# A change to a kernel

A Trainium2 kernel in Tile for eight cores. Each change is traced through the code before it is run; then its result is given, and at the end why.

## The inputs

From the reference program:

~~~python
kernel_name = 'mk_adj_resnorm_d1_adj_r2_c4870f'
_drawn_inputs = setup_float32
def setup_float32(seed: int=0):
    np.random.seed(seed)
    _w = jnp.asarray
    def _rec_inputs():
        import jax
        import jax.numpy as jnp
        _gk = jax.random.key(0)
        x = -0.001547 + 1.001 * jax.random.normal(jax.random.fold_in(_gk, 1), (1354, 64), jnp.float32)
        _w = (1.0 + jnp.arange(1354, dtype=jnp.float32)) ** (-0.5)
        _w = _w / _w.mean()
        _pij = jnp.clip(0.0118168 * _w[:, None] * _w[None, :], 0.0, 1.0)
        _a = jax.random.uniform(jax.random.fold_in(_gk, 2), (1354, 1354)) < _pij
        _a = jnp.logical_or(_a, jnp.eye(1354, dtype=bool))
        _af = _a.astype(jnp.float32)
        _af = _af * jax.random.uniform(jax.random.fold_in(_gk, 3), (1354, 1354), jnp.float32, 0.05, 1)
        adj = _af
        return (x, adj)
    x, adj = _rec_inputs()
    def _L0_gnn_setup():
        import jax, jax.numpy as jnp
        import numpy as np
        def _laplacian(A):
            d = jnp.sum(A, axis=-1)
            dinv = 1.0 / jnp.sqrt(d)
            return A * dinv[:, None] * dinv[None, :]
        def _poly(A, theta):
            t = jax.nn.sigmoid(theta)
            N = A.shape[-1]
            P = jnp.eye(N, dtype=A.dtype)
            seg = P
            for i in range(theta.shape[0]):
                seg = seg @ A
                P = P + seg * t[i]
            return P
        key = jax.random.key(0)
        k1, k2, k3, k4 = jax.random.split(key, 4)
        N, DIN, DOUT, K_CHEB = (2048, 64, 64, 2)
        return {'x': jax.random.normal(k1, (N, DIN), dtype=jnp.float32), 'A': jax.random.uniform(k2, (N, N), dtype=jnp.float32), 'theta': jax.random.normal(k3, (K_CHEB,), dtype=jnp.float32), 'W': jax.random.normal(k4, (DOUT, DIN), dtype=jnp.float32) / np.float32(np.sqrt(DIN)), 'b': jnp.zeros((DOUT,), dtype=jnp.float32), 'k': 4}
    _L0_gnn_all = _L0_gnn_setup()
    _L0_gnn_in = {k: v for k, v in _L0_gnn_all.items() if k in ('theta', 'W', 'b')}
    del _L0_gnn_all
    return {'x': x, 'adj': adj, 'L0_gnn_theta': _L0_gnn_in['theta'], 'L0_gnn_W': _L0_gnn_in['W'], 'L0_gnn_b': _L0_gnn_in['b']}
def setup_float32(seed=0):
    import zlib
    import numpy as np
    out = dict(_drawn_inputs(seed))
    spreads = {'L0_gnn_b': (0.0, 0.1)}
    factors = {'L0_gnn_theta': 64.0}
    for name, (base, spread) in spreads.items():
        noise = np.random.default_rng([zlib.crc32(name.encode()), seed]).standard_normal(out[name].shape)
        drawn = base * np.exp(spread * noise) if base else spread * noise
        out[name] = jnp.asarray(drawn.astype(out[name].dtype))
    for name, factor in factors.items():
        out[name] = (out[name] * factor).astype(out[name].dtype)
    return out
def setup_inputs():
    return {k: jnp.asarray(v).astype(jnp.bfloat16) for k, v in setup_float32(0).items()}
~~~

## The kernel

This version passes the check below.

~~~python
import numpy as np
import concourse.bass as bass
from concourse import mybir
BF = mybir.dt.bfloat16
F32 = mybir.dt.float32
ALU = mybir.AluOpType
ACTF = mybir.ActivationFunctionType
ET = mybir.EngineType
N = 1354
R = 176
NT = 11
NB = 11
HB = (80, 96)
HO = (0, 80)
def bank(b):
    return (b // 2, b % 2) if b < 8 else ((4, 0), (5, 0), (4, 1))[b - 8]
def col(t):
    return 2 * t if t < 5 else 2 * (t - 5) + 1
CH = [(0, 256), (256, 512), (512, 768), (768, 1024), (1024, 1280), (1280, N)]
def input_shard_spec():
    return {}
def kernel(tc, ins, outs):
    nc = tc.nc
    x, A, theta, W, bias, out = (
        ins["x"], ins["adj"], ins["L0_gnn_theta"], ins["L0_gnn_W"], ins["L0_gnn_b"], outs[0],
    )
    G8 = [list(range(8))]
    sync = mybir.DependencyInfo(mybir.DependencyClass.Sync, mybir.DependencyReason.DATA)
    tab = np.zeros((8, 128, 16), np.float32)
    for r in range(8):
        for m in range(16):
            tab[r, 16 * r + m, m] = 1.0
    tabd = nc.inline_tensor(tab.reshape(1024, 16), name="rank_rows")
    pid = nc.sync.partition_id()
    apid = nc.scalar.partition_id()
    with tc.sbuf_pool(name="sb", bufs=1) as sb, tc.psum_pool(name="ps", bufs=2) as pp, tc.psum_pool(name="pT", bufs=1) as pT:
        def ps(shape, dt=F32):
            return pp.tile(shape, dt, tag="ps", name="ps")
        def st(shape, dt, name):
            return sb.tile(shape, dt, name=name)
        Aa = st([128, NT, N], BF, "Aa")
        own = st([96, 2, 8 * R], BF, "own")
        AT = st([128, NT, R], BF, "AT")
        L = st([128, NT, R], BF, "L")
        E = st([128, 16], F32, "E")
        junk = st([96, 2, N], BF, "junk")
        ident = st([128, 128], BF, "ident")
        idf = st([128, 128], F32, "idf")
        zz = st([128, 2 * R], BF, "zz")
        xj = st([128, 10, 64], BF, "xj")
        xl = st([74, 64], BF, "xl")
        xT = st([64, NB, 128], BF, "xT")
        wm = st([64, 1], F32, "wm")
        xW = st([128, NB, 64], BF, "xW")
        Wt = st([64, 64], BF, "Wt")
        WT = st([64, 64], BF, "WT")
        xo = st([96, 2, 64], BF, "xo")
        bb = st([96, 64], BF, "bb")
        xb = st([96, 2, 64], F32, "xb")
        xbm = st([96, 2], F32, "xbm")
        th = st([128, 2], BF, "th")
        tt = st([128, 2], F32, "tt")
        eps = st([96, 1], F32, "eps")
        warm = st([96, 1], F32, "warm")
        sg = [st([128, 2, R], BF, f"sg{i}") for i in range(2)]
        Gh = [st([128, 2, R], BF, f"Gh{i}") for i in range(2)]
        xWh = st([128, 3, 64], BF, "xWh")
        Gt = [st([128, 2, R], F32, f"G{i}") for i in range(6)]
        St = [st([128, 2, R], BF, f"S{i}") for i in range(6)]
        dk = st([128, 12], F32, "dk")
        sel = st([36, 12], BF, "sel")
        dinv = st([128, 12], F32, "dinv")
        lk = st([128, 12], F32, "lk")
        dt0 = st([128, 12], F32, "dt0")
        u0 = st([128, 12, 2], BF, "u0")
        yk = st([128, 24], F32, "yk")
        ys = st([128, 12], F32, "ys")
        u = st([128, 12], F32, "u")
        u1 = st([128, 12, 2], BF, "u1")
        yo = st([96, 4], F32, "yo")
        wo = st([96, 2], F32, "wo")
        res = st([96, 2, 64], BF, "res")
        every = st([88, 16, 64], BF, "every")
        dp = st([96, 2, 2], F32, "dp")
        dsum = st([96, 2], F32, "dsum")
        sdo = st([96, 2], F32, "sdo")
        co = st([96, 2], F32, "co")
        cj = st([128, 12], F32, "cj")
        e = st([128, 12], F32, "e")
        ic3 = st([128, 3, 12], BF, "ic3")
        icS = st([36, 128], BF, "icS")
        icT = st([36, 12, 128], BF, "icT")
        t8 = st([96, 2, 8], F32, "t8")
        top = st([96, 2, 6, 8], F32, "top")
        with tc.collective(replica_groups=G8, shared_outs=[dk[:], yk[:], cj[:], every[:]], sems=5) as cc, \
                tc.manual_schedule(engines={ET.PE, ET.Activation, ET.DVE, ET.SP, ET.Pool}):
            s_d, s_y, s_w, s_o, s_p = cc.sems
            nc.vector.memset(eps[:], 1e-5)
            nc.scalar.dma_start(out=th[:], in_=theta[:].partition_broadcast(128))
            nc.scalar.activation(warm[:], eps[:], ACTF.Sigmoid)
            def own_rows(dst, src, eng1, r1):
                v = src[0:1280, :].rearrange("(b m) j -> b m j", m=128)
                ra = nc.s_assert_within(pid * 16 + 1280 - ((pid + 3) >> 3) * 48, 0, 1344,
                                        skip_runtime_bounds_check_because="16 * rank + 1280, 48 less from rank 5 on")
                rb = nc.s_assert_within((pid & 3) * 16 + 1290, 0, 1348,
                                        skip_runtime_bounds_check_because="16 * (rank mod 4) + 1290")
                nc.sync.dma_start(out=dst[0:80, 0], in_=v[0:5, bass.ds(pid * 16, 16), :])
                eng1.dma_start(out=dst[0:80, 1], in_=v[5:10, bass.ds(r1 * 16, 16), :])
                nc.sync.dma_start(out=dst[80:90, 1], in_=src[bass.ds(ra, 10), :])
                nc.sync.dma_start(out=dst[90:96, 1], in_=src[bass.ds(rb, 6), :])
            def load_chunk(i, after=None, part=None):
                c0, c1 = CH[i]
                d = []
                if part != 1:
                    d.append(nc.sync.dma_start(out=Aa[:, 0:10, c0:c1], in_=A[0:1280, c0:c1].rearrange("(t p) j -> p t j", p=128)))
                if part != 0:
                    d.append(nc.sync.dma_start(out=Aa[0:74, 10, c0:c1], in_=A[1280:N, c0:c1]))
                if after is not None:
                    tc.add_manual_dep(d[0].ins, after.ins.name, sync,
                                      reason="exchanges go ahead of the rows in the DMA queue")
            own_rows(own[:, :, 0:N], A, nc.scalar, apid)
            nc.sync.dma_start(out=xj[:], in_=x[0:1280, :].rearrange("(p b) f -> p b f", b=10))
            load_chunk(0)
            nc.sync.dma_start(out=E[:], in_=tabd[bass.ds(pid * 128, 128), :])
            nc.gpsimd.memset(ident[:], 0.0)
            nc.gpsimd.affine_select(out=ident[:], in_=ident[:], compare_op=ALU.not_equal, fill=1.0, base=0,
                                    pattern=[[-1, 128]], channel_multiplier=1)
            nc.gpsimd.memset(sel[:], 0.0)
            for z in range(3):
                nc.gpsimd.affine_select(out=sel[:], in_=sel[:], compare_op=ALU.not_equal, fill=1.0, base=-12 * z,
                                        pattern=[[-1, 12]], channel_multiplier=1)
            nc.vector.memset(zz[:], 0.0)
            nc.vector.memset(own[:, :, N:8 * R], 0.0)
            nc.vector.memset(Gt[4][:, 1, :], 0.0)
            nc.vector.memset(dp[:], 0.5)
            nc.vector.memset(top[:], 0.0)
            nc.vector.memset(t8[:], 0.0)
            nc.vector.tensor_copy(idf[:], ident[:])
            nc.scalar.activation(tt[:], th[:], ACTF.Sigmoid)
            nc.scalar.activation(warm[:], eps[:], ACTF.Abs_reciprocal_sqrt)
            scr = pT.tile([128, 2, R], F32, tag="T5", name="scr")
            Tb = [pT.tile([128, 2, R], F32, tag=f"T{i}", name="T") for i in range(5)]
            def t_zero(c):
                w = 2 if c < 5 else 1
                nc.tensor.matmul(Tb[c][:, 0:w, :], zz[:, 0:128], zz[:, 0:w * R], start=True, stop=False, skip_group_check=True)
            nc.tensor.matmul(scr[:], zz[:, 0:128], zz[:], start=True, stop=True, skip_group_check=True)
            for c in (0, 1, 2, 3, 4, 0, 1, 2, 3, 4):
                t_zero(c)
            SPL = 830
            for h in range(2):
                m = HB[h]
                nc.vector.tensor_scalar(junk[0:m, h, 0:SPL], own[0:m, h, 0:SPL], 1.0, 0.0, ALU.mult, ALU.add,
                                        accum_out=dp[0:m, h, 0:1])
                nc.scalar.activation(junk[0:m, h, SPL:N], own[0:m, h, SPL:N], ACTF.Copy, accum_out=dp[0:m, h, 1:2])
            di = nc.vector.tensor_tensor(dsum[:], dp[:, :, 0], dp[:, :, 1], ALU.add)
            own_pat = "R (b s) f -> S (R s) (b f)"
            inc = cc.remote_dma_broadcast_einops(dk[:], dsum[:], remote_sem=s_d, repeat=own_pat, sizes={"s": 16, "b": 6})
            cc.wait_inc(s_d, inc, acquire=[dk[:]])
            def own_t(h, pa, ts):
                m = HB[h]
                for k, t in enumerate(ts):
                    nc.tensor.transpose(pa[:, k, 0:m], own[0:m, h, 128 * t:128 * t + 128], ident[0:m, 0:m])
            pa0 = ps([128, NT, 80], BF)
            own_t(0, pa0, range(11))
            pa1 = ps([128, 10, 96], BF)
            own_t(1, pa1, range(10))
            pa2 = scr[:, 1, 0:48].bitcast(BF).unsqueeze(1)
            own_t(1, pa2, [10])
            nc.vector.tensor_copy(AT[:, :, 0:80], pa0[:])
            nc.scalar.copy(AT[:, 5:10, 80:R], pa1[:, 5:10])
            nc.vector.tensor_copy(AT[:, 0:5, 80:R], pa1[:, 0:5])
            nc.vector.tensor_copy(AT[:, 10, 80:R], pa2[:, 0, :])
            load_chunk(1, di)
            nc.sync.dma_start(out=xl[:], in_=x[1280:N, :])
            nc.sync.dma_start(out=Wt[:], in_=W[:, :])
            xTv = xT[:, 0:10, :].rearrange("d b p -> d (b p)").rearrange("d (p b) -> d b p", b=10)
            pxs = [ps([64, 6, 128], BF)]
            for b in range(6):
                nc.tensor.transpose(pxs[0][:, b, :], xj[:, b, :], ident[:])
            t_zero(1)
            t_zero(1)
            pxs.append(ps([64, 6, 128], BF))
            for b in range(6, 10):
                nc.tensor.transpose(pxs[1][:, b - 6, :], xj[:, b, :], ident[:])
            t_zero(1)
            t_zero(1)
            def t_init(c):
                if c < 4:
                    nc.scalar.activation(Tb[c][:], AT[:, 2 * c:2 * c + 2, :], ACTF.Copy, scale=tt[:, 0:1])
                elif c == 4:
                    nc.scalar.activation(Tb[c][:], AT[:, 8:11:2, :], ACTF.Copy, scale=tt[:, 0:1])
                else:
                    nc.scalar.activation(Tb[c][:, 0], AT[:, 9, :], ACTF.Copy, scale=tt[:, 0:1])
            def t_diag(b):
                n = 128 if b < 10 else 74
                c, o = bank(b)
                v = Tb[c][0:n, o, 16 * b:16 * b + 16]
                nc.vector.scalar_tensor_tensor(v, E[0:n], dk[0:n, col(b):col(b) + 1], v, ALU.mult, ALU.add)
            nc.scalar.activation(u0[:, :, 0], dk[:], ACTF.Abs_reciprocal_sqrt)
            nc.scalar.activation(dinv[:], dk[:], ACTF.Abs_reciprocal_sqrt)
            t_init(0)
            nc.vector.reciprocal(lk[:], dk[:])
            nc.vector.tensor_tensor(u0[:, :, 1], dinv[:], u0[:, :, 0], ALU.subtract)
            nc.vector.tensor_scalar(lk[:], lk[:], tt[:, 1:2], None, ALU.mult)
            def scale_rows(eng, t):
                k = lk[:, col(t):col(t) + 1]
                if eng is nc.scalar:
                    nc.scalar.activation(L[:, t, :], AT[:, t, :], ACTF.Copy, scale=k)
                else:
                    eng.tensor_scalar(L[:, t, :], AT[:, t, :], k, None, ALU.mult)
            for t in (0, 1, 2, 3, 4, 6, 7, 8):
                scale_rows(nc.vector, t)
            for t in (9, 10):
                scale_rows(nc.gpsimd, t)
            scale_rows(nc.scalar, 5)
            def matvec(pv, v):
                for h in range(2):
                    for t in range(NT):
                        nc.tensor.matmul(pv[0:HB[h], h, :], AT[:, t, HO[h]:HO[h] + HB[h]], v[:, col(t), :],
                                         start=(t == 0), stop=(t == NT - 1), skip_group_check=True)
            py = scr[0:96, 0, 0:4]
            matvec(py.rearrange("p (h z) -> p h z", z=2), u0)
            yi = nc.scalar.copy(yo[:], py)
            inc = cc.remote_dma_broadcast_einops(yk[:], yo[:], remote_sem=s_y, repeat=own_pat, sizes={"s": 16, "b": 6})
            cc.wait_inc(s_y, inc, acquire=[yk[:]])
            load_chunk(2, yi)
            own_rows(xo, x, nc.sync, pid)
            nc.sync.dma_start(out=bb[:], in_=bias[:].partition_broadcast(96))
            t_init(1)
            nc.vector.tensor_scalar(dt0[:], dinv[:], tt[:, 0:1], None, ALU.mult)
            nc.scalar.activation(sdo[:], dsum[:], ACTF.Abs_reciprocal_sqrt)
            nc.vector.tensor_tensor(sdo[:], sdo[:], dsum[:], ALU.mult)
            nc.scalar.copy(xTv[:, 0:6], pxs[0][:])
            def block(b, ts=range(NT)):
                c, o = bank(b)
                n = 128 if b < 10 else 74
                for t in ts:
                    k = 128 if t < 10 else 74
                    nc.tensor.matmul(Tb[c][0:n, o, :], Aa[0:k, t, 128 * b:128 * b + n], L[0:k, t, :],
                                     start=False, stop=(t == NT - 1), skip_group_check=True)
            block(0)
            block(1)
            ykv = yk[:].rearrange("p (c z) -> p c z", z=2)
            nc.vector.tensor_tensor(ys[:], ykv[:, :, 0], ykv[:, :, 1], ALU.add)
            nc.vector.tensor_tensor(ys[:], ys[:], lk[:], ALU.mult)
            nc.vector.tensor_tensor(u1[:, :, 0], ys[:], dt0[:], ALU.add)
            nc.vector.tensor_tensor(u[:], ys[:], dt0[:], ALU.add)
            nc.vector.tensor_tensor(u1[:, :, 1], u[:], u1[:, :, 0], ALU.subtract)
            nc.tensor.transpose(pxs[1][:, 4, 0:74], xl[:], ident[0:74, 0:74])
            nc.scalar.copy(xTv[:, 6:10], pxs[1][:, 0:4])
            nc.scalar.copy(xT[:, 10, 0:74], pxs[1][:, 4, 0:74])
            pz = scr[0:96, 0, 8:12].rearrange("p (h z) -> p h z", z=2)
            matvec(pz, u1)
            for b in range(4):
                t_diag(b)
            nc.vector.tensor_reduce(wo[:], pz, mybir.AxisListType.X, ALU.add)
            for h in range(2):
                nc.vector.scalar_tensor_tensor(wo[:, h:h + 1], wo[:, h:h + 1], sdo[:, h:h + 1], dsum[:, h:h + 1],
                                               ALU.mult, ALU.add)
            ci = nc.scalar.activation(co[:], wo[:], ACTF.Abs_reciprocal_sqrt)
            inc = cc.remote_dma_broadcast_einops(cj[:], co[:], remote_sem=s_w, repeat=own_pat, sizes={"s": 16, "b": 6})
            cc.wait_inc(s_w, inc, acquire=[cj[:]])
            load_chunk(3, ci)
            load_chunk(4)
            load_chunk(5)
            t_init(2)
            t_init(3)
            t_init(4)
            pw = ps([64, 64], BF)
            nc.tensor.transpose(pw[:], Wt[:], ident[0:64, 0:64])
            nc.vector.tensor_reduce(wm[:], pw[:], mybir.AxisListType.X, ALU.add)
            nc.vector.tensor_scalar(wm[:], wm[:], 1.0 / 64, None, ALU.mult)
            nc.vector.tensor_scalar(WT[:], pw[:], wm[:], None, ALU.subtract)
            for b in (4, 5, 6, 7, 8, 10):
                t_diag(b)
            block(2)
            block(3)
            Tb.append(pT.tile([128, 2, R], F32, tag="T5", name="T"))
            t_zero(5)
            nc.vector.reciprocal(e[:], cj[:])
            nc.vector.tensor_scalar(e[:], e[:], -0.5, None, ALU.mult)
            nc.vector.tensor_copy(ic3[:, 0], e[:])
            nc.vector.tensor_copy(ic3[:, 2], e[:])
            nc.vector.tensor_tensor(ic3[:, 1], e[:], ic3[:, 0], ALU.subtract)
            def xw(g):
                bs = range(0, 6) if g == 0 else range(6, NB)
                px = ps([128, 6, 64], F32)
                for b in bs:
                    n = 128 if b < 10 else 74
                    nc.tensor.matmul(px[0:n, b - bs[0], :], xT[:, b, 0:n], WT[:], start=True, stop=True,
                                     skip_group_check=True)
                if g == 0:
                    nc.scalar.copy(xW[:, 0:6, :], px[:])
                else:
                    nc.scalar.copy(xW[:, 6:10, :], px[:, 0:4])
                    nc.scalar.copy(xW[0:74, 10, :], px[0:74, 4])
            def icvec():
                pi = ps([36, 128], BF)
                nc.tensor.transpose(pi[:], ic3[:].rearrange("p z c -> p (z c)"), ident[:])
                nc.scalar.copy(icS[:], pi[:])
                nc.gpsimd.tensor_tensor(icT[:], icS[:].unsqueeze(1).to_broadcast([36, 12, 128]),
                                        sel[:].unsqueeze(2).to_broadcast([36, 12, 128]), ALU.mult)
            def evac(bs):
                for b in bs:
                    c, o = bank(b)
                    n = 128 if b < 10 else 74
                    nc.scalar.activation(Gt[c][0:n, o, :], Tb[c][0:n, o, :], ACTF.Copy, scale=cj[0:n, col(b):col(b) + 1])
            def tmax(bs, slot):
                w = 128 * len(bs) if slot is not None else 82
                pn = ps([96, 2, w])
                if slot is None:
                    for h in range(2):
                        nc.vector.max(pn[:, h, 74:82], top[:, h].rearrange("p c e -> p (c e)"))
                for h in range(2):
                    for k, b in enumerate(bs):
                        c, o = bank(b)
                        n = 128 if b < 10 else 74
                        nc.tensor.transpose(pn[0:HB[h], h, 128 * k:128 * k + n], Gt[c][0:n, o, HO[h]:HO[h] + HB[h]],
                                            idf[0:n, 0:n])
                for h in range(2):
                    nc.vector.max(top[0:HB[h], h, slot, :] if slot is not None else t8[0:HB[h], h, :], pn[0:HB[h], h, 0:w])
            def centre_own():
                for h in range(2):
                    m = HB[h]
                    nc.vector.tensor_tensor(xb[0:m, h], xo[0:m, h], bb[0:m], ALU.add)
                    nc.vector.tensor_reduce(xbm[0:m, h:h + 1], xb[0:m, h], mybir.AxisListType.X, ALU.add)
                    nc.gpsimd.tensor_scalar(xbm[0:m, h:h + 1], xbm[0:m, h:h + 1], 1.0 / 64, None, ALU.mult)
                    nc.gpsimd.tensor_tensor(xb[0:m, h], xb[0:m, h], xbm[0:m, h:h + 1].to_broadcast([m, 64]), ALU.subtract)
            def keep_warm(k):
                for c in range(k):
                    nc.tensor.matmul(Tb[c % 4][:], zz[:, 0:128], zz[:], start=False, stop=False, skip_group_check=True)
            evac((0, 1, 2, 3))
            block(4)
            tmax((0, 1), 0)
            block(5)
            tmax((2, 3), 1)
            evac((4, 5))
            t_init(5)
            t_diag(9)
            icvec()
            block(6)
            xw(0)
            tmax((4, 5), 2)
            block(7)
            evac((6, 7))
            xw(1)
            nc.gpsimd.tensor_scalar(xWh[:], xW[:, 0:3], 0.5, None, ALU.mult)
            for c in range(2):
                nc.gpsimd.tensor_copy(Gh[c][:, 0:2 - c], Gt[c][:, 0:2 - c])
            centre_own()
            block(8)
            tmax((6, 7), 3)
            evac((8,))
            block(9)
            tmax((8,), 4)
            evac((9,))
            block(10, range(0, 5))
            tmax((9,), 5)
            block(10, range(5, NT))
            keep_warm(3)
            evac((10,))
            tmax((10,), None)
            pr = ps([96, 2, 64])
            def aggregate(b, src, xs, last):
                n = 128 if b < 10 else 74
                for h in (1, 0):
                    nc.tensor.matmul(pr[0:HB[h], h, :], src[bank(b)[0]][0:n, bank(b)[1], HO[h]:HO[h] + HB[h]], xs[0:n, b, :],
                                     start=(src is Gh and b == 0 and h == 1), stop=last, skip_group_check=True)
            for b in range(3):
                aggregate(b, Gh, xWh, False)
            keep_warm(3)
            th3 = st([96, 2, 36], BF, "th3")
            thv = st([96, 2], F32, "thv")
            thT = st([36, R], BF, "thT")
            nc.vector.tensor_tensor(th3[:, :, 0:24], t8[:, :, 3:4].to_broadcast([96, 2, 24]), t8[:, :, 4:5].to_broadcast([96, 2, 24]),
                                    ALU.add)
            nc.vector.tensor_tensor(thv[:], t8[:, :, 3], t8[:, :, 4], ALU.add)
            nc.vector.tensor_tensor(th3[:, :, 24:36], thv[:].unsqueeze(2).to_broadcast([96, 2, 12]), th3[:, :, 0:12], ALU.subtract)
            pt = ps([36, R], BF)
            for h in range(2):
                nc.tensor.transpose(pt[:, HO[h]:HO[h] + HB[h]], th3[0:HB[h], h, :], ident[0:HB[h], 0:HB[h]])
            nc.vector.tensor_copy(thT[:], pt[:])
            keep_warm(2)
            for b in (0, 1, 4, 5, 2, 3, 6, 7, 8, 10, 9):
                c, j = bank(b)
                n = 128 if b < 10 else 74
                nc.tensor.matmul(Tb[c][0:n, j, :], icT[:, col(b), 0:n], thT[:], start=False, stop=True,
                                 skip_group_check=True)
            for b in range(3):
                c, j = bank(b)
                nc.scalar.activation(sg[c][:, j], Tb[c][:, j], ACTF.Sign)
                nc.gpsimd.tensor_tensor(St[c][:, j], sg[c][:, j], Gh[c][:, j], ALU.mult)
            for c, j0, j1 in ((2, 0, 2), (3, 0, 2), (1, 1, 2), (4, 0, 2), (5, 0, 1)):
                nc.vector.scalar_tensor_tensor(St[c][:, j0:j1, :], Tb[c][:, j0:j1, :], 0.0, Gt[c][:, j0:j1, :],
                                               ALU.is_ge, ALU.mult)
            for b in (4, 5, 0, 6, 7, 1, 3, 8, 10, 2, 9):
                aggregate(b, St, xWh if b < 3 else xW, b == 9)
            o = st([96, 2, 64], F32, "o")
            sq = st([96, 2, 64], F32, "sq")
            vs = st([96, 2], F32, "vs")
            rs = st([96, 2], F32, "rs")
            for h in range(2):
                m = HB[h]
                nc.vector.scalar_tensor_tensor(o[0:m, h, :], pr[0:m, h, :], co[0:m, h:h + 1], xb[0:m, h, :], ALU.mult, ALU.add)
            nc.scalar.activation(sq[0:80, 0, :], o[0:80, 0, :], ACTF.Square, accum_out=vs[0:80, 0:1])
            nc.scalar.activation(rs[0:80, 0:1], vs[0:80, 0:1], ACTF.Abs_reciprocal_sqrt, bias=eps[0:80], scale=1.0 / 64)
            nc.vector.scalar_tensor_tensor(sq[:, 1, :], o[:, 1, :], 1.0, o[:, 1, :], ALU.mult, ALU.mult, accum_out=vs[:, 1:2])
            nc.scalar.activation(rs[:, 1:2], vs[:, 1:2], ACTF.Abs_reciprocal_sqrt, bias=eps[:], scale=1.0 / 64)
            incs = []
            for h in range(2):
                m = HB[h]
                nc.vector.tensor_scalar(res[0:m, h, :], o[0:m, h, :], rs[0:m, h:h + 1], None, ALU.mult)
                incs.append(cc.remote_dma_broadcast_einops(every[40 * h:40 * h + m // 2], res[0:m, h, :], remote_sem=(s_o, s_p)[h],
                                                           repeat="R (b s) f -> S (b R) s f", sizes={"s": 16, "b": m // 16}))
            ov = out[0:1344, :].rearrange("(p r) f -> p (r f)", r=16)
            ev = every[:].rearrange("p s f -> p (s f)")
            cc.wait_inc(s_o, incs[0], acquire=[every[0:40]])
            nc.sync.dma_start(out=ov[0:40], in_=ev[0:40])
            cc.wait_inc(s_p, incs[1], acquire=[every[40:88]])
            nc.scalar.dma_start(out=ov[40:84], in_=ev[40:84])
            nc.sync.dma_start(out=out[1344:N, :].rearrange("r f -> (r f)").unsqueeze(0), in_=ev[84:85, 0:640])
~~~

## The check

Each version is built for the chip and then run in the instruction-level simulator with its race detector on. The run must end, and the outputs must be finite and agree with the reference within bounds. A version can fail by a data race, a semaphore race, a deadlock, NaN or inf, wrong values, a read of memory that it has not written, or a refusal by the build. The simulator fills memory that was never written with NaN and refuses most reads of bytes that still belong to an earlier tile. Tile gives a tile its slot at its first write; tiles of one tag take their slots in the order in which the code first writes them, while other ready work may be reordered; a deadlock over slots is found when the kernel is built.

## Change 1, to the kernel above

~~~diff
--- before.py
+++ after.py
@@ -62,9 +62,12 @@
         tt = st([128, 2], F32, "tt")
         eps = st([96, 1], F32, "eps")
         warm = st([96, 1], F32, "warm")
-        sg = [st([128, 2, R], BF, f"sg{i}") for i in range(2)]
-        Gh = [st([128, 2, R], BF, f"Gh{i}") for i in range(2)]
-        xWh = st([128, 3, 64], BF, "xWh")
+        sg = [st([128, 2, R], BF, f"sg{i}") for i in range(3)]
+        Gh = [st([128, 2, R], BF, f"Gh{i}") for i in range(3)]
+        xWh = st([128, 6, 64], BF, "xWh")
+        xbc = st([96, 2, 64], F32, "xbc")
+        sco = st([96, 2], F32, "sco")
+        epb = st([96, 2], F32, "epb")
         Gt = [st([128, 2, R], F32, f"G{i}") for i in range(6)]
         St = [st([128, 2, R], BF, f"S{i}") for i in range(6)]
         dk = st([128, 12], F32, "dk")
@@ -108,19 +111,20 @@
                 eng1.dma_start(out=dst[0:80, 1], in_=v[5:10, bass.ds(r1 * 16, 16), :])
                 nc.sync.dma_start(out=dst[80:90, 1], in_=src[bass.ds(ra, 10), :])
                 nc.sync.dma_start(out=dst[90:96, 1], in_=src[bass.ds(rb, 6), :])
-            def load_chunk(i, after=None, part=None):
+            def load_chunk(i, t0=0, t1=NT, after=None):
                 c0, c1 = CH[i]
                 d = []
-                if part != 1:
-                    d.append(nc.sync.dma_start(out=Aa[:, 0:10, c0:c1], in_=A[0:1280, c0:c1].rearrange("(t p) j -> p t j", p=128)))
-                if part != 0:
+                m = min(t1, 10)
+                if t0 < m:
+                    d.append(nc.sync.dma_start(out=Aa[:, t0:m, c0:c1],
+                                               in_=A[128 * t0:128 * m, c0:c1].rearrange("(t p) j -> p t j", p=128)))
+                if t1 == NT:
                     d.append(nc.sync.dma_start(out=Aa[0:74, 10, c0:c1], in_=A[1280:N, c0:c1]))
                 if after is not None:
                     tc.add_manual_dep(d[0].ins, after.ins.name, sync,
                                       reason="exchanges go ahead of the rows in the DMA queue")
             own_rows(own[:, :, 0:N], A, nc.scalar, apid)
-            nc.sync.dma_start(out=xj[:], in_=x[0:1280, :].rearrange("(p b) f -> p b f", b=10))
-            load_chunk(0)
+            load_chunk(0, 0, 9)
             nc.sync.dma_start(out=E[:], in_=tabd[bass.ds(pid * 128, 128), :])
             nc.gpsimd.memset(ident[:], 0.0)
             nc.gpsimd.affine_select(out=ident[:], in_=ident[:], compare_op=ALU.not_equal, fill=1.0, base=0,
@@ -146,7 +150,7 @@
             nc.tensor.matmul(scr[:], zz[:, 0:128], zz[:], start=True, stop=True, skip_group_check=True)
             for c in (0, 1, 2, 3, 4, 0, 1, 2, 3, 4):
                 t_zero(c)
-            SPL = 830
+            SPL = 900
             for h in range(2):
                 m = HB[h]
                 nc.vector.tensor_scalar(junk[0:m, h, 0:SPL], own[0:m, h, 0:SPL], 1.0, 0.0, ALU.mult, ALU.add,
@@ -170,20 +174,10 @@
             nc.scalar.copy(AT[:, 5:10, 80:R], pa1[:, 5:10])
             nc.vector.tensor_copy(AT[:, 0:5, 80:R], pa1[:, 0:5])
             nc.vector.tensor_copy(AT[:, 10, 80:R], pa2[:, 0, :])
-            load_chunk(1, di)
-            nc.sync.dma_start(out=xl[:], in_=x[1280:N, :])
-            nc.sync.dma_start(out=Wt[:], in_=W[:, :])
-            xTv = xT[:, 0:10, :].rearrange("d b p -> d (b p)").rearrange("d (p b) -> d b p", b=10)
-            pxs = [ps([64, 6, 128], BF)]
-            for b in range(6):
-                nc.tensor.transpose(pxs[0][:, b, :], xj[:, b, :], ident[:])
-            t_zero(1)
-            t_zero(1)
-            pxs.append(ps([64, 6, 128], BF))
-            for b in range(6, 10):
-                nc.tensor.transpose(pxs[1][:, b - 6, :], xj[:, b, :], ident[:])
-            t_zero(1)
-            t_zero(1)
+            load_chunk(0, 9, NT, di)
+            load_chunk(1, 0, 5)
+            for c in (1, 2, 3, 4, 1, 2, 3):
+                t_zero(c)
             def t_init(c):
                 if c < 4:
                     nc.scalar.activation(Tb[c][:], AT[:, 2 * c:2 * c + 2, :], ACTF.Copy, scale=tt[:, 0:1])
@@ -223,14 +217,26 @@
             yi = nc.scalar.copy(yo[:], py)
             inc = cc.remote_dma_broadcast_einops(yk[:], yo[:], remote_sem=s_y, repeat=own_pat, sizes={"s": 16, "b": 6})
             cc.wait_inc(s_y, inc, acquire=[yk[:]])
-            load_chunk(2, yi)
-            own_rows(xo, x, nc.sync, pid)
-            nc.sync.dma_start(out=bb[:], in_=bias[:].partition_broadcast(96))
+            load_chunk(1, 5, NT, yi)
+            nc.sync.dma_start(out=xj[:], in_=x[0:1280, :].rearrange("(p b) f -> p b f", b=10))
+            load_chunk(2)
+            nc.sync.dma_start(out=xl[:], in_=x[1280:N, :])
+            nc.sync.dma_start(out=Wt[:], in_=W[:, :])
             t_init(1)
             nc.vector.tensor_scalar(dt0[:], dinv[:], tt[:, 0:1], None, ALU.mult)
             nc.scalar.activation(sdo[:], dsum[:], ACTF.Abs_reciprocal_sqrt)
             nc.vector.tensor_tensor(sdo[:], sdo[:], dsum[:], ALU.mult)
-            nc.scalar.copy(xTv[:, 0:6], pxs[0][:])
+            xTv = xT[:, 0:10, :].rearrange("d b p -> d (b p)").rearrange("d (p b) -> d b p", b=10)
+            def x_t(g):
+                bs = range(0, 6) if g == 0 else range(6, 10)
+                px = ps([64, 6, 128], BF)
+                for b in bs:
+                    nc.tensor.transpose(px[:, b - bs[0], :], xj[:, b, :], ident[:])
+                if g == 1:
+                    nc.tensor.transpose(px[:, 4, 0:74], xl[:], ident[0:74, 0:74])
+                nc.scalar.copy(xTv[:, bs[0]:bs[0] + len(bs)], px[:, 0:len(bs)])
+                if g == 1:
+                    nc.scalar.copy(xT[:, 10, 0:74], px[:, 4, 0:74])
             def block(b, ts=range(NT)):
                 c, o = bank(b)
                 n = 128 if b < 10 else 74
@@ -246,9 +252,6 @@
             nc.vector.tensor_tensor(u1[:, :, 0], ys[:], dt0[:], ALU.add)
             nc.vector.tensor_tensor(u[:], ys[:], dt0[:], ALU.add)
             nc.vector.tensor_tensor(u1[:, :, 1], u[:], u1[:, :, 0], ALU.subtract)
-            nc.tensor.transpose(pxs[1][:, 4, 0:74], xl[:], ident[0:74, 0:74])
-            nc.scalar.copy(xTv[:, 6:10], pxs[1][:, 0:4])
-            nc.scalar.copy(xT[:, 10, 0:74], pxs[1][:, 4, 0:74])
             pz = scr[0:96, 0, 8:12].rearrange("p (h z) -> p h z", z=2)
             matvec(pz, u1)
             for b in range(4):
@@ -260,12 +263,16 @@
             ci = nc.scalar.activation(co[:], wo[:], ACTF.Abs_reciprocal_sqrt)
             inc = cc.remote_dma_broadcast_einops(cj[:], co[:], remote_sem=s_w, repeat=own_pat, sizes={"s": 16, "b": 6})
             cc.wait_inc(s_w, inc, acquire=[cj[:]])
-            load_chunk(3, ci)
+            load_chunk(3, after=ci)
             load_chunk(4)
+            own_rows(xo, x, nc.sync, pid)
+            nc.sync.dma_start(out=bb[:], in_=bias[:].partition_broadcast(96))
             load_chunk(5)
             t_init(2)
             t_init(3)
             t_init(4)
+            block(2)
+            x_t(0)
             pw = ps([64, 64], BF)
             nc.tensor.transpose(pw[:], Wt[:], ident[0:64, 0:64])
             nc.vector.tensor_reduce(wm[:], pw[:], mybir.AxisListType.X, ALU.add)
@@ -273,8 +280,8 @@
             nc.vector.tensor_scalar(WT[:], pw[:], wm[:], None, ALU.subtract)
             for b in (4, 5, 6, 7, 8, 10):
                 t_diag(b)
-            block(2)
             block(3)
+            x_t(1)
             Tb.append(pT.tile([128, 2, R], F32, tag="T5", name="T"))
             t_zero(5)
             nc.vector.reciprocal(e[:], cj[:])
@@ -290,7 +297,7 @@
                     nc.tensor.matmul(px[0:n, b - bs[0], :], xT[:, b, 0:n], WT[:], start=True, stop=True,
                                      skip_group_check=True)
                 if g == 0:
-                    nc.scalar.copy(xW[:, 0:6, :], px[:])
+                    nc.scalar.activation(xWh[:], px[:], ACTF.Copy, scale=0.5)
                 else:
                     nc.scalar.copy(xW[:, 6:10, :], px[:, 0:4])
                     nc.scalar.copy(xW[0:74, 10, :], px[0:74, 4])
@@ -344,10 +351,12 @@
             block(7)
             evac((6, 7))
             xw(1)
-            nc.gpsimd.tensor_scalar(xWh[:], xW[:, 0:3], 0.5, None, ALU.mult)
-            for c in range(2):
-                nc.gpsimd.tensor_copy(Gh[c][:, 0:2 - c], Gt[c][:, 0:2 - c])
+            for c in range(3):
+                nc.gpsimd.tensor_copy(Gh[c][:], Gt[c][:])
             centre_own()
+            nc.vector.tensor_tensor(sco[:], wo[:], co[:], ALU.mult)
+            nc.vector.tensor_scalar(epb[:], wo[:], 1e-5, None, ALU.mult)
+            nc.gpsimd.tensor_tensor(xbc[:], xb[:], sco[:].unsqueeze(2).to_broadcast([96, 2, 64]), ALU.mult)
             block(8)
             tmax((6, 7), 3)
             evac((8,))
@@ -360,15 +369,19 @@
             keep_warm(3)
             evac((10,))
             tmax((10,), None)
-            pr = ps([96, 2, 64])
-            def aggregate(b, src, xs, last):
+            pr = []
+            def aggregate(b, src, xs, h, last):
                 n = 128 if b < 10 else 74
-                for h in (1, 0):
-                    nc.tensor.matmul(pr[0:HB[h], h, :], src[bank(b)[0]][0:n, bank(b)[1], HO[h]:HO[h] + HB[h]], xs[0:n, b, :],
-                                     start=(src is Gh and b == 0 and h == 1), stop=last, skip_group_check=True)
-            for b in range(3):
-                aggregate(b, Gh, xWh, False)
-            keep_warm(3)
+                c, j = bank(b)
+                nc.tensor.matmul(pr[h][0:HB[h], :], src[c][0:n, j, HO[h]:HO[h] + HB[h]], xs[0:n, b, :],
+                                 start=False, stop=last, skip_group_check=True)
+            for h in range(2):
+                m = HB[h]
+                pr.append(ps([96, 64]))
+                nc.tensor.matmul(pr[h][0:m, :], idf[0:m, 0:m], xbc[0:m, h, :], start=True, stop=False, skip_group_check=True)
+                for b in range(6):
+                    aggregate(b, Gh, xWh, h, False)
+                keep_warm(1)
             th3 = st([96, 2, 36], BF, "th3")
             thv = st([96, 2], F32, "thv")
             thT = st([36, R], BF, "thT")
@@ -376,40 +389,46 @@
                                     ALU.add)
             nc.vector.tensor_tensor(thv[:], t8[:, :, 3], t8[:, :, 4], ALU.add)
             nc.vector.tensor_tensor(th3[:, :, 24:36], thv[:].unsqueeze(2).to_broadcast([96, 2, 12]), th3[:, :, 0:12], ALU.subtract)
-            pt = ps([36, R], BF)
+            pt = Tb[5][0:36, 1, 0:R // 2].bitcast(BF)
             for h in range(2):
                 nc.tensor.transpose(pt[:, HO[h]:HO[h] + HB[h]], th3[0:HB[h], h, :], ident[0:HB[h], 0:HB[h]])
             nc.vector.tensor_copy(thT[:], pt[:])
             keep_warm(2)
-            for b in (0, 1, 4, 5, 2, 3, 6, 7, 8, 10, 9):
+            for b in (9, 0, 1, 6, 7, 2, 3, 8, 10, 4, 5):
                 c, j = bank(b)
                 n = 128 if b < 10 else 74
                 nc.tensor.matmul(Tb[c][0:n, j, :], icT[:, col(b), 0:n], thT[:], start=False, stop=True,
                                  skip_group_check=True)
-            for b in range(3):
-                c, j = bank(b)
-                nc.scalar.activation(sg[c][:, j], Tb[c][:, j], ACTF.Sign)
-                nc.gpsimd.tensor_tensor(St[c][:, j], sg[c][:, j], Gh[c][:, j], ALU.mult)
-            for c, j0, j1 in ((2, 0, 2), (3, 0, 2), (1, 1, 2), (4, 0, 2), (5, 0, 1)):
-                nc.vector.scalar_tensor_tensor(St[c][:, j0:j1, :], Tb[c][:, j0:j1, :], 0.0, Gt[c][:, j0:j1, :],
-                                               ALU.is_ge, ALU.mult)
-            for b in (4, 5, 0, 6, 7, 1, 3, 8, 10, 2, 9):
-                aggregate(b, St, xWh if b < 3 else xW, b == 9)
-            o = st([96, 2, 64], F32, "o")
+            def direct(c, w=2):
+                nc.vector.scalar_tensor_tensor(St[c][:, 0:w, :], Tb[c][:, 0:w, :], 0.0, Gt[c][:, 0:w, :], ALU.is_ge, ALU.mult)
+            def signed(eng, c, j0, j1):
+                nc.scalar.activation(sg[c][:, j0:j1], Tb[c][:, j0:j1], ACTF.Sign)
+                eng.tensor_tensor(St[c][:, j0:j1], sg[c][:, j0:j1], Gh[c][:, j0:j1], ALU.mult)
+            direct(5, 1)
+            signed(nc.gpsimd, 0, 0, 1)
+            signed(nc.gpsimd, 0, 1, 2)
+            direct(3)
+            signed(nc.gpsimd, 1, 0, 1)
+            direct(4)
+            signed(nc.vector, 1, 1, 2)
+            signed(nc.vector, 2, 0, 2)
+            for b in (9, 0, 6, 7, 1, 8, 10, 3, 4, 5, 2):
+                for h in range(2):
+                    aggregate(b, St, xWh if b < 6 else xW, h, b == 2)
             sq = st([96, 2, 64], F32, "sq")
             vs = st([96, 2], F32, "vs")
             rs = st([96, 2], F32, "rs")
-            for h in range(2):
-                m = HB[h]
-                nc.vector.scalar_tensor_tensor(o[0:m, h, :], pr[0:m, h, :], co[0:m, h:h + 1], xb[0:m, h, :], ALU.mult, ALU.add)
-            nc.scalar.activation(sq[0:80, 0, :], o[0:80, 0, :], ACTF.Square, accum_out=vs[0:80, 0:1])
-            nc.scalar.activation(rs[0:80, 0:1], vs[0:80, 0:1], ACTF.Abs_reciprocal_sqrt, bias=eps[0:80], scale=1.0 / 64)
-            nc.vector.scalar_tensor_tensor(sq[:, 1, :], o[:, 1, :], 1.0, o[:, 1, :], ALU.mult, ALU.mult, accum_out=vs[:, 1:2])
-            nc.scalar.activation(rs[:, 1:2], vs[:, 1:2], ACTF.Abs_reciprocal_sqrt, bias=eps[:], scale=1.0 / 64)
+            nc.scalar.activation(sq[0:80, 0, :], pr[0][0:80], ACTF.Square, accum_out=vs[0:80, 0:1])
+            o1 = st([96, 64], F32, "o1")
+            nc.vector.tensor_copy(o1[:], pr[1][:])
+            nc.vector.scalar_tensor_tensor(sq[:, 1, :], o1[:], 1.0, o1[:], ALU.mult, ALU.mult, accum_out=vs[:, 1:2])
+            nc.scalar.activation(rs[0:80, 0:1], vs[0:80, 0:1], ACTF.Abs_reciprocal_sqrt, bias=epb[0:80, 0:1], scale=1.0 / 64)
+            nc.scalar.activation(rs[:, 1:2], vs[:, 1:2], ACTF.Abs_reciprocal_sqrt, bias=epb[:, 1:2], scale=1.0 / 64)
+            nc.vector.tensor_scalar(res[0:80, 0, :], pr[0][0:80], rs[0:80, 0:1], None, ALU.mult)
+            nc.vector.tensor_scalar(res[:, 1, :], o1[:], rs[:, 1:2], None, ALU.mult)
             incs = []
             for h in range(2):
                 m = HB[h]
-                nc.vector.tensor_scalar(res[0:m, h, :], o[0:m, h, :], rs[0:m, h:h + 1], None, ALU.mult)
                 incs.append(cc.remote_dma_broadcast_einops(every[40 * h:40 * h + m // 2], res[0:m, h, :], remote_sem=(s_o, s_p)[h],
                                                            repeat="R (b s) f -> S (b R) s f", sizes={"s": 16, "b": m // 16}))
             ov = out[0:1344, :].rearrange("(p r) f -> p (r f)", r=16)
~~~

### Trace

**Step 1. Hunks in order.**
- Tiles: `sg` and `Gh` grow from 2 to 3, `xWh` from 3 to 6 blocks; `xbc`, `sco`, `epb` are new.
- `load_chunk` takes a row-tile range. Chunk 0 loads tiles 0..8 first, tiles 9 and 10 after `di`. Chunk 1 is split 0..4 and 5..10.
- `SPL` goes from 830 to 900.
- The early `pxs` transposes (tag `ps`) are replaced by `t_zero` on banks 1,2,3,4,1,2,3; `x_t(g)` does the x transposes later.
- Loads of `xj`, `xl`, `Wt`, `xo`, `bb` move later.
- `block(2)`, `x_t(0)`, `pw`, `block(3)`, `x_t(1)` are interleaved.
- `xw(0)` writes `xWh` at scale 0.5 and no longer writes `xW[:, 0:6]`.
- `Gh` copies cover `Gt[0..2]` whole; `sco`, `epb`, `xbc` are computed after `centre_own()`.
- `pr` becomes two `ps` tiles, seeded through `idf` and `xbc`.
- `pt` moves into the unused half of `Tb[5]`.
- Threshold order, masks, aggregation and the final norm are rewritten.

**Step 2. Loads.** `load_chunk(0, 0, 9)`: m = 9, rows 0..1151, no tail because `t1` is 9. `load_chunk(0, 9, NT, di)`: m = 10, rows 1152..1279, then the 74-row tail. Chunk 1 gives 0..4, then 5..9 with the tail. `load_chunk(2)` and `load_chunk(3, after=ci)` use the defaults. All 11 tiles of every chunk arrive, and Tile orders `block` after them. `d` is never empty where `after` is used. `SPL` only moves the split point of a sum: 0..899 and 900..1353, still covering N.

**Step 3. Moved x path.** Does any reader precede its writer? `xj` is loaded after `yi` and first read in `x_t(0)`; `xl` is read in `x_t(1)`, `Wt` in `pw`, `xo` and `bb` in `centre_own`. Each load is written above its reader. `x_t(0)` fills b 0..5, and `x_t(1)` fills 6..9 plus 74 columns in place 4. `xw` comes later, so `xT` is complete.

**Step 4. Slots of tag `ps`.** The order is pa0, pa1, px0, pw, px1, then the `tmax`, `pi` and `xw` tiles. px1 needs the slot of px0 or of pw, released by a scalar copy behind `t_init(2..4)` or by the subtract into `WT`; these depend on nothing in px1. At the end `pr[0]` follows the pn of `(9,)` and `pr[1]` follows the last pn. No `ps` tile comes after them, because `pt` no longer uses the tag. The two held slots therefore block nothing.

**Step 5. Masks and `xW`.** The old reader of `xW[:, 0:6]` would see unwritten bytes, but `xWh if b < 6 else xW` sends blocks 0..5 to `xWh`. `signed` covers Tb[0], Tb[1] and Tb[2], which are blocks 0..5; `direct` covers Tb[3], Tb[4] and Tb[5] slot 0, which are 6,7,8,10,9. `Gh[c][:]` for c 0..2 copies blocks 0..5, all evacuated at 128 partitions. In `Gt[4][:, 1]` partitions 74..127 come from the early memset. The mask set is complete.

**Step 6. `xbc`.** The new line is `nc.gpsimd.tensor_tensor(xbc[:], xb[:], sco[:]...to_broadcast([96, 2, 64]), ALU.mult)`, over 96 partitions and both halves. Who writes `xb`? Only `centre_own`: `nc.vector.tensor_tensor(xb[0:m, h], ...)` and the in-place gpsimd subtract, with m = HB[h]. For h = 0, m = 80; for h = 1, m = 96. So `xb[80:96, 0, :]`, 16 partitions by 64 floats, has no writer. The memsets cover `eps, zz, own, Gt[4], dp, top, t8, ident, sel`, not `xb`. `xb` has its own name in a bufs=1 pool, so no earlier fill reaches it.

Before the change every read of `xb` was cut to `[0:m, h]`, including `xb[0:m, h, :]` in the final combine. The full-height read is new. `sco` is complete: `wo` comes from `pz` in `scr`, zeroed over 128 partitions by the first matmul, and `dp` is memset to 0.5, so `co` is finite. The bad operand is `xb` alone. The product on those partitions is NaN by the fill. The matmul takes `xbc[0:m, h, :]`, 80 rows for h = 0, so the NaN would not reach the output; the read itself is of memory never written.

**Step 7. `pt` in `Tb[5]`.** `pt = Tb[5][0:36, 1, 0:R // 2].bitcast(BF)` shares the 2 KiB bank with `Tb[5][:, 0]`, which holds block 9. The Trainium skill's PSUM page says a transpose of 2-byte elements clears its bank's written bits whatever its flag, and the zero region is the whole bank times the quadrants written. Thirty-six partitions touch quadrants 0 and 1, partitions 0..63. Is anything still to be accumulated there? Yes: the first threshold matmul is b = 9 into `Tb[5][0:128, 0]` with `start=False`, ordered after the transposes through `thT`. On partitions 0..63 it meets clear bits and overwrites, leaving only minus the threshold term. `direct(5, 1)` then tests `is_ge` 0 and drops columns 1152..1215 from every row whose threshold is positive. This is a second fault, giving finite wrong values.

**Step 8. Remaining arithmetic.** `pr + xb * wo * co` is the old `o` divided by `co`, since `co` is the reciprocal root of `wo`; the bias `1e-5 * wo` scales to match. `pr[h]` opens with `start=True` on its own bank, and the fp32 pair `idf`, `xbc` is uniform in dtype. Each DVE instruction takes one PSUM tensor, and gpsimd takes none. These hold.

**Step 9. Ranking.** Two faults stand. The `xb[80:96, 0]` read occurs on every schedule and comes before block 8's evacuation is needed; the cleared bits act only near the end and would show in the final comparison. The unwritten read should therefore be met first. A NaN report on the way is the nearest alternative name for the same event, and wrong values would follow if that read were tolerated.

Verdict before the run: it reads memory that it has not written, or goes out of bounds (chance of passing: 4 in 100).

### Result

The version read memory that it had not written, or went out of bounds.

~~~text
concourse.bass_interp.WorkerFailure: Worker process crashed during simulation: 1 (exit code 1), 2 (exit code 1), 3 (exit code 1), 4 (exit code 1), 5 (exit code 1), 6 (exit code 1), 7 (exit code 1), 8 (exit code 1)
Worker 1 raised RuntimeError: Attempt to read data for sbuf tensor xb_125 (id: 24) accessed memory that's partially uninitialized
(The other workers' errors are in this exception's `raised`, and on stderr.)
~~~

## Trying a fix

Step 6 found it: `xb_125` is `xb`, whose partitions 80..95 of half 0 are read unwritten when `xbc` is formed; worker 1's text names no range. Each half needs its own `HB[h]` rows. Step 7's cleared bits are mended too: `pt` gets a `ps` tile before `pr[1]`.

~~~diff
--- before.py
+++ after.py
@@ -357,5 +357,7 @@
             nc.vector.tensor_tensor(sco[:], wo[:], co[:], ALU.mult)
             nc.vector.tensor_scalar(epb[:], wo[:], 1e-5, None, ALU.mult)
-            nc.gpsimd.tensor_tensor(xbc[:], xb[:], sco[:].unsqueeze(2).to_broadcast([96, 2, 64]), ALU.mult)
+            for h in range(2):
+                m = HB[h]
+                nc.gpsimd.tensor_tensor(xbc[0:m, h], xb[0:m, h], sco[0:m, h:h + 1].to_broadcast([m, 64]), ALU.mult)
             block(8)
             tmax((6, 7), 3)
@@ -376,5 +378,5 @@
                 nc.tensor.matmul(pr[h][0:HB[h], :], src[c][0:n, j, HO[h]:HO[h] + HB[h]], xs[0:n, b, :],
                                  start=False, stop=last, skip_group_check=True)
-            for h in range(2):
+            def open_half(h):
                 m = HB[h]
                 pr.append(ps([96, 64]))
@@ -383,4 +385,5 @@
                     aggregate(b, Gh, xWh, h, False)
                 keep_warm(1)
+            open_half(0)
             th3 = st([96, 2, 36], BF, "th3")
             thv = st([96, 2], F32, "thv")
@@ -390,9 +393,10 @@
             nc.vector.tensor_tensor(thv[:], t8[:, :, 3], t8[:, :, 4], ALU.add)
             nc.vector.tensor_tensor(th3[:, :, 24:36], thv[:].unsqueeze(2).to_broadcast([96, 2, 12]), th3[:, :, 0:12], ALU.subtract)
-            pt = Tb[5][0:36, 1, 0:R // 2].bitcast(BF)
+            pt = ps([36, R], BF)
             for h in range(2):
                 nc.tensor.transpose(pt[:, HO[h]:HO[h] + HB[h]], th3[0:HB[h], h, :], ident[0:HB[h], 0:HB[h]])
             nc.vector.tensor_copy(thT[:], pt[:])
             keep_warm(2)
+            open_half(1)
             for b in (9, 0, 1, 6, 7, 2, 3, 8, 10, 4, 5):
                 c, j = bank(b)
~~~

The multiply now reads only written rows, 80 and 96, the same rows the seed matmuls take. `pt` no longer clears bits in `Tb[5]`. The two `ps` slots go to `pr[0]`, then `pt`, then `pr[1]` after the copy into `thT`, which depends on nothing in `pr[1]`, so no slot cycle arises. PSUM stays at eight banks. The remaining risk is a later fault in the rewritten tail that the stopped run could not show. Chance of passing: 86 in 100.

The patched version passed the check.

The run confirms that the patched version passes; it was not run on a chip. The `xbc` edit cures the reported read. The `pt` edit was not run apart from it, so the run does not prove that the shared bank gave wrong values. What is given up: `pt` leaves the unused half of `Tb[5]`, and the opening matmuls of `pr[1]` now wait for the copy into `thT`.

## Why change 1 failed

The check refuses most reads of unwritten bytes, this one included, even when the result in those lanes is dropped; the rule comes from its terms and the message. Before the change, the final combine was cut to `xb[0:m, h, :]`, and that cut was the protection.

For step 7 the rule is from the Trainium skill's PSUM page. `pt` had its own `ps` tile before the change.

On a chip this read does no harm: the seed matmul leaves those lanes out. Only the checker objects to it.

The trace in hindsight. Step 6 decided it, and its finding on the operand holds.

The result settles what step 9 left open, whether the read would be tolerated: it is refused, although by step 6 its value never reaches the output. Step 7's second fault was never run alone. The failing version stopped before its outputs were compared, and the patched version has `pt` in a tile of its own, so the runs neither bear that fault out nor refute it.

To carry over. When per-half instructions cut to `[0:m, h]` are followed by a new instruction over the whole tile, check that every partition of every half has a writer, even where the extra lanes are never used afterwards.
